# Conditioned residual projection of batched activations by seven-product block matrix multiplication

A Trainium2 kernel in raw Bass, and a series of changes to it. Each change is traced through the code, then its result is given.

The kernel builds one conditioned weight matrix per batch from `w0`, `w1` and a rank-limited term, and multiplies it with that batch's activations. Batch 0 runs as a plain product, and the batches in `FAST` run as seven block products over sums of quarters, listed in `STEPS`. Each fp32 operand of these products is split into a high part by the scalar engine and a low part by the vector engine, and the tensor engine accumulates three products of these parts in PSUM. The sync queue loads activation quarters into six `raw` slots, gpsimd adds quarters by accumulating DMAs, and the scalar and vector engines evacuate the results to `pairs`. Order between engines comes from explicit semaphores: `x_lo` and `p_lo` release operands, `tile_done`, `bank_free` and `block_out` hand PSUM banks over, `ac_done` counts rank results, and `x_stepped` and the `_added` semaphores order the quarter sums.

## The inputs

The reference program's inputs, by name, type and shape:

~~~text
x: float32 [8, 1024, 512]
cond_1024: float32 [8, 512]
L0_cond_base_layer: float32 [512, 512]
L0_cond_w1: float32 [512, 512]
L0_cond_b1: float32 [512]
L0_cond_w2: float32 [512, 8192]
L0_cond_b2: float32 [8192]
L0_cond_ln_g: float32 [512]
L0_cond_ln_b: float32 [512]
L1_cond_weight: float32 [512, 512]
~~~

## The kernel

This version passes the check below. Parts that the changes do not touch are left out, as marked.

~~~python
from contextlib import ExitStack
import concourse.bass as bass
from concourse import mybir
ALU = mybir.AluOpType
ACT = mybir.ActivationFunctionType
F32 = mybir.dt.float32
F32R = mybir.dt.float32r
P = 128
B = 8
T = 1024
D = 512
RANK = 8
KC = D // P
HALVES = 2
TH = T // HALVES
UNITS = 16
STORED = 5
BANKS = 4
RTMP = 2
LN_EPS = 1e-5
D_EPS = 1e-8
YS_SCALE = float(D) ** -0.5
STREAMS = 7
PAIRS = 4
RAW = 6
X_RING = 4
Q_RING = 8
FAST = (1, 2, 3, 4, 5, 6, 7)
STEPS = (("a11", "b11", 0, True), ("a12", "b21", 2, True), ("s2", "t2", 0, False), ("s3", "t3", 2, True),
         ("s1", "t1", 0, False), ("s4", "b22", 0, False), ("a22", "t4", 2, False))
X_QUARTER = {"b11": (0, 0), "b21": (0, 1), "b12": (1, 0), "b22": (1, 1)}
X_LAST = {(0, 0): "t1", (0, 1): "t4", (1, 0): "t3", (1, 1): "b22", "sum": "t2"}
X_HOME = {"b11": (0, 0), "b21": (0, 1), "b22": (1, 1), "t1": (0, 0), "t3": (1, 0), "t4": (0, 1), "t2": "sum"}
X_LOADS = (((1, 0), (0, 0), (0, 1), (1, 1)), ((0, 0), (0, 1), (1, 0), (1, 1)))
Q_HOME = {"a11": (0, 0), "a12": (0, 1), "a22": (1, 1), "s2": (0, 0), "s3": (1, 0), "s4": (0, 1), "s1": "sum"}
ORDER = (1, 3, 0, 5, 6, 7)
NO = {b: i for i, b in enumerate(ORDER)}
FIRST = 3
PAIR = (2, 4)
PAIR_SLOT = {"b11": 0, "b21": 1, "t2": 2, "t3": 3, "t1": 4, "b22": 0, "t4": 1}
PAIR_T = ("b11", "b21", "t2", "t1", "t3", "b22", "t4")
PAIR_S = ("s1", "s3", "s2", "s4")
LATE_AT = {(2, 4): (5, 0), (2, 5): (5, 1), (2, 6): (5, 2), (3, 0): (5, 3), (3, 5): (6, 0), (3, 6): (6, 1),
           (4, 4): (6, 2), (4, 5): (6, 3), (5, 5): (7, 0), (5, 6): (7, 1), (6, 0): (7, 2), (6, 1): (7, 3)}
RIGHT_IN = {2: 5, 3: 6, 5: 7}
W2_AFTER = {(1, 2): 7, ("pair", 1): 5, ("pair", 4): 4}
W2_HOME = (0, 1, 2, 3, 4, 5, 6, 0, 1, 2, 3, 4, 0, 1, 2, 3)
def cond_residual_kernel(nc, xT, condp, w0T, w0n, w1n, wm, w2u, b2q, out):
    ctx = ExitStack()
    with ctx:
        def sb(name, shape, dt=F32):
            return ctx.enter_context(nc.sbuf_tensor(name, shape, dt))
        def sem(name):
            return ctx.enter_context(nc.semaphore(name))
        base = sb("base", [P, STORED, KC, D])
        w0s = sb("w0s", [P, 2, KC, D], F32R)
        qs = sb("qs", [P, Q_RING, 2, D], F32R)
# ... lines 58 to 85 left out
        d_row = nc.dram_tensor("d_row", (P, KC), F32).ap()
# ... lines 87 to 95 left out
        def pair_t(x):
            at = PAIR_SLOT[x]
            return xs[:, at] if at < X_RING else qs[:, 6:8]
        def w0_quarter(i, j):
            return w0raw[:, 2 * j:2 * j + 2, 2 * P * i:2 * P * i + 2 * P]
        s_raw = {"s1": s1_raw, "s3": w0_quarter(1, 0), "s2": w0_quarter(0, 0), "s4": w0_quarter(0, 1)}
        def w1_part(i, j, k):
            return w1s[:, 2 * i + k, 2 * P * j:2 * P * j + 2 * P]
        def pair_block(o, j):
            return base[:, PAIR[0] - 1:PAIR[1]:PAIR[1] - PAIR[0], o, 2 * P * j:2 * P * j + 2 * P]
# ... lines 106 to 109 left out
        tiles = [ctx.enter_context(nc.psum_tensor(f"tile{i}", [P, D], F32)) for i in range(BANKS)]
        acc2 = ctx.enter_context(nc.psum_tensor("acc2", [P, D], F32))
        spare = ctx.enter_context(nc.psum_tensor("spare", [P, D], F32))
        aux = [ctx.enter_context(nc.psum_tensor(f"aux{i}", [P, D], F32)) for i in range(2)]
# ... lines 114 to 173 left out
        ac_done = sem("ac_done")
        p_summed = sem("p_summed")
        p_hi = sem("p_hi")
        p_lo = sem("p_lo")
        x_hi = sem("x_hi")
        x_lo = sem("x_lo")
        x_stepped = sem("x_stepped")
        t3_added = sem("t3_added")
        t1_added = sem("t1_added")
        dts_turned = sem("dts_turned")
        q_stepped = sem("q_stepped")
        block_out = sem("block_out")
        s_stepped = sem("s_stepped")
        s_hi = sem("s_hi")
        s_lo = sem("s_lo")
        t_scaled = sem("t_scaled")
        t_eyed = sem("t_eyed")
        t_stepped = sem("t_stepped")
        t_hi = sem("t_hi")
# ... lines 193 to 196 left out
        EARLY = FIRST * KC
        x_op, q_op, tile_no, act_no, dve_no, x_used, q_used = {}, {}, {}, {}, {}, [], []
        raw_at, raw_loads, raw_after, loads, had, comes_free = {}, {}, {}, [0] * RAW, [None] * RAW, list(range(RAW))
        n_tile, n_act, n_dve = EARLY, EARLY - KC, 0
        for b in range(B):
# ... lines 202 to 216 left out
            else:
                for h in range(HALVES):
                    for cp in range(2):
                        x_op[b, (h, cp)] = len(x_used)
                        x_used.append(n_tile + (h + 1) * KC)
                    for o in range(KC):
                        tile_no[b, h, o] = n_tile + h * KC + o + 1
                        act_no[b, h, o] = n_act + h * KC + o + 1
                for cc in range(KC):
                    q_op[b, cc] = len(q_used)
                    q_used.append(n_tile + HALVES * KC)
                n_tile += HALVES * KC
            n_act += HALVES * KC
            if b in FAST:
                b12, b11, b21, t2, b22, left = comes_free
                homes = {(1, 0): b12, (0, 0): b11, (0, 1): b21, "sum": t2, (1, 1): b22}
                comes_free = [left, t2, b12, b11, b22, b21]
            else:
                homes = {(h, cp): comes_free[2 * h + cp] for h in range(HALVES) for cp in range(2)}
                comes_free = comes_free[4:] + comes_free[:4]
            for home, at in homes.items():
                raw_at[b, home], raw_after[b, home] = at, had[at]
                had[at] = x_op[b, X_LAST[home] if b in FAST else home] + 1
                if home != "sum":
                    loads[at] += 1
                    raw_loads[b, home] = loads[at]
        def x_raw(b, home):
            return raw[raw_at[b, home]]
        def raw_loaded(engine, b, home):
            engine.wait_ge(x_loaded[raw_at[b, home]], 16 * raw_loads[b, home])
        def x_slot(b, x):
            return xs[:, x_op[b, x] % X_RING]
        def q_slot(b, q):
            return qs[:, q_op[b, q] % Q_RING]
        def q_raw(b, home):
            if home == "sum":
                return q_sum[:]
            i, j = home
            return base[:, (b - 1) % STORED, 2 * j:2 * j + 2, 2 * P * i:2 * P * i + 2 * P]
        def late_fast(b):
            return KC * len([f for f in FAST if STORED <= f <= b])
        def keep(b, cc):
            return (b - 1) * KC + cc + 1
# ... lines 260 to 270 left out
        def _(sp):
            def load_w2(unit):
                at = W2_HOME[unit]
                if at in W2_HOME[:unit]:
                    sp.wait_ge(acc2_steps, max(u for u in range(unit) if W2_HOME[u] == at) + 1)
                elif at == 5:
                    sp.wait_ge(h_turned, 1)
                elif at == 6:
                    sp.wait_ge(h_done, 1)
                sp.dma_start(streams[at], w2u[unit]).then_inc(w2_loaded[at], 16)
            def load_x(b, h, cp):
                at = raw_at[b, (h, cp)]
                if raw_after[b, (h, cp)]:
                    sp.wait_ge(x_lo, raw_after[b, (h, cp)])
                else:
                    sp.wait_ge(acc2_steps, UNITS)
                sp.dma_start(raw[at], xT[b, h, cp]).then_inc(x_loaded[at], 16)
            sp.dma_start(cond_prm[:], condp).then_inc(cond_loaded, 16)
            sp.dma_start(w1s[:, 0], w1n[:, 0]).then_inc(w1_loaded[0], 16)
            sp.dma_start(w1s[:, 1], w1n[:, 1]).then_inc(w1_loaded[1], 16)
            sp.dma_start(w0raw[:, 1], w0T[:, 1]).then_inc(w0_loaded[1], 16)
            for kc in range(2, KC):
                sp.dma_start(w1s[:, kc], w1n[:, kc]).then_inc(w1_loaded[kc], 16)
            for kc in range(2, KC):
                sp.dma_start(w0raw[:, kc], w0T[:, kc]).then_inc(w0_loaded[kc], 16)
            sp.dma_start(wms, wm).then_inc(wm_loaded, 16)
            for unit in range(UNITS):
                load_w2(unit)
            sp.wait_ge(mask_ready, 1)
            sp.dma_start(b2s, b2q).then_inc(b2_loaded, 16)
            sp.wait_ge(t_lo, len(PAIR_T))
            sp.dma_start(w0nat, w0n).then_inc(w0n_loaded, 16)
            def store_block(b, name, slot):
                h, oh = int(name[2]) - 1, int(name[1]) - 1
                sp.wait_ge(block_out, dve_no[b, name, 1])
                sp.dma_start(out[b, h, oh], pairs[:, slot]).then_inc(stored[slot], 16)
            for b in range(B):
                quarters = X_LOADS[b not in FAST]
                if b - 2 in FAST and b - 1 in FAST:
                    store_block(b - 2, "c21", 1)
                load_x(b, *quarters[0])
                load_x(b, *quarters[1])
                if b - 1 in FAST:
                    store_block(b - 1, "c11", 0)
                elif b - 2 in FAST:
                    store_block(b - 2, "c21", 1)
                load_x(b, *quarters[2])
                load_x(b, *quarters[3])
                if b - 1 in FAST:
                    store_block(b - 1, "c22", 2)
            if B - 2 in FAST:
                store_block(B - 2, "c21", 1)
            if B - 1 in FAST:
                store_block(B - 1, "c11", 0)
                store_block(B - 1, "c22", 2)
                for m in range(2):
                    sp.wait_ge(block_out, dve_no[B - 1, "c21", m])
                    sp.dma_start(out[B - 1, 0, 1, :, m:m + 1], pairs[:, 1, m:m + 1]).then_inc(stored[1], 16)
            for i in range(PAIRS):
                sp.wait_ge(stored[i], 16 * (B + (i == (1 if B - 1 in FAST else PAIRS - 1))))
        @block.gpsimd
        def _(pool):
            nc.gpsimd.memset(ones[:], 1.0).then_inc(pool_step, 1)
            nc.gpsimd.memset(base[:, 1, 2, 0:2 * P], 0.0).then_inc(pool_step, 1)
            nc.gpsimd.memset(sel3, 0.0).then_inc(pool_step, 1)
            nc.gpsimd.memset(eye4[:], 0.0).then_inc(pool_step, 1)
            pool.wait_ge(pool_step, 4)
            nc.gpsimd.affine_select(out=ident[:], in_=ones[:], compare_op=ALU.is_equal, fill=0.0, base=0,
                                    pattern=[[-1, P]], channel_multiplier=1).then_inc(consts_ready, 1)
            nc.gpsimd.affine_select(out=sel3, in_=sel3, compare_op=ALU.not_equal, fill=1.0, base=0,
                                    pattern=[[-4, 32], [-1, 4]], channel_multiplier=1).then_inc(consts_ready, 1)
            nc.gpsimd.affine_select(out=eye4[:], in_=eye4[:], compare_op=ALU.not_equal, fill=1.0, base=0,
                                    pattern=[[-1, 4], [1, 4]], channel_multiplier=0).then_inc(consts_ready, 1)
            pool.wait_ge(consts_ready, 3)
            for c in range(2):
                for g in range(2):
                    for q in range(2):
                        src = ident[:, q * 64:(q + 1) * 64].rearrange("p (r b) -> p r b", b=B)[:, :, 4 * g:4 * g + 4]
                        dst = perm[:, 2 * c + g].rearrange("p (u v r b) -> p u v r b", u=2, v=2, b=4)
                        for i in range(2):
                            at = dst[:, q, i] if c else dst[:, i, q]
                            nc.gpsimd.tensor_copy(at, src).then_inc(perm_ready, 1)
            def add_t3(b):
                raw_loaded(pool, b, (1, 0))
                nc.gpsimd.dma_start(x_raw(b, (1, 0)), xT[b, 1, 1], accum_op=ALU.add).then_inc(t3_added, 16)
            def add_t1(b):
                pool.wait_ge(x_lo, x_op[b, "b11"] + 1)
                pool.wait_ge(x_stepped, 2 * FAST.index(b) + 1)
                nc.gpsimd.dma_start(x_raw(b, (0, 0)), xT[b, 1, 0], accum_op=ALU.add).then_inc(t1_added, 16)
            def masked(b):
                if b < 4:
                    pool.wait_ge(squared, 1)
                else:
                    pool.wait_ge(squared, 2)
                if b == 2:
                    pool.wait_ge(tile_done, EARLY)
                elif b > 2:
                    pool.wait_ge(ac_done, keep(b - 2, KC - 1))
                nc.gpsimd.tensor_scalar(amk[:, b % 2], asq[:, b // 4].bitcast(F32), mask[:, 0, b % 4:b % 4 + 1], None,
                                        ALU.mult).then_inc(amk_ready, 1)
            pool.wait_ge(mask_ready, 1)
            masked(0)
            masked(1)
            masked(2)
            add_t3(1)
            masked(3)
            add_t1(1)
            add_t3(2)
            masked(4)
            add_t1(2)
            add_t3(3)
            masked(5)
            masked(6)
            add_t1(3)
            add_t3(4)
            masked(7)
            add_t1(4)
            add_t3(5)
            add_t1(5)
            add_t3(6)
            add_t1(6)
            add_t3(7)
            add_t1(7)
        @block.scalar
        def _(act):
            nc.scalar.dma_start(w0raw[:, 0], w0T[:, 0]).then_inc(w0_loaded[0], 16)
            act.wait_ge(pool_step, 1)
            nc.scalar.activation(lns[:, 15, 0:1], ones[:, 0:1], ACT.Sqrt)
            def w0_high(kc):
                act.wait_ge(w0_eyed, kc + 1)
                nc.scalar.copy(w0s[:, 0, kc], w0raw[:, kc]).then_inc(w0_hi, 1)
            def r_high(b, kc):
                act.wait_ge(r_eyed, b * KC + kc + 1)
                rs_free(act, b, kc)
                nc.scalar.copy(rs[:, kc, 0], rtmp[:, kc % RTMP]).then_inc(r_hi, 1)
            def evacuate_base(b, chunks=range(KC)):
                for cc in chunks:
                    act.wait_ge(tile_done, b * KC + cc + 1)
                    nc.scalar.copy(base[:, ORDER[b] - 1, cc, :], tiles[cc][:]).then_inc(bank_free, 1)
            def w1_square(kc):
                act.wait_ge(w1_loaded[kc], 16)
                nc.scalar.activation(w1sq[:, kc], w1s[:, kc], ACT.Square).then_inc(w1sq_ready, 1)
# ... lines 413 to 452 left out
            def t_high(x):
                nc.scalar.copy(pair_t(x)[:, 0], pair_raw[x]).then_inc(t_hi, 1)
            def pair_evacuate(name, j, oh, h):
                for m in range(2):
                    act.wait_ge(pair_done, 2 * j + m + 1)
                    nc.scalar.copy(pair_block(2 * oh + m, h),
                                   tiles[m][:].rearrange("p (g n) -> p g n", g=2)).then_inc(pair_copied, 1)
# ... lines 460 to 475 left out
            act.wait_ge(t_stepped, 9)
            t_high("t3")
            act.wait_ge(t_eyed, 8)
            act.wait_ge(pair_done, 2)
            t_high("b22")
            pair_evacuate("a", 0, 0, 0)
            act.wait_ge(t_stepped, 13)
            act.wait_ge(pair_done, 4)
            t_high("t4")
            r_high(2, 0)
            r_high(2, 1)
            pair_evacuate("b", 2, 1, 0)
            r_high(2, 2)
            r_high(2, 3)
            pair_evacuate("c", 4, 1, 1)
            def x_high(b, x):
                home = X_HOME[x] if b in FAST else x
                if b in FAST and x in ("t2", "t4"):
                    act.wait_ge(x_stepped, 2 * FAST.index(b) + (1 if x == "t2" else 2))
                elif b in FAST and x[0] == "t":
                    act.wait_ge(t3_added if x == "t3" else t1_added, 16 * (FAST.index(b) + 1))
                else:
                    raw_loaded(act, b, home)
                if x_op[b, x] >= X_RING:
                    act.wait_ge(tile_done, x_used[x_op[b, x] - X_RING])
                nc.scalar.copy(x_slot(b, x)[:, 0], x_raw(b, home)).then_inc(x_hi, 1)
            def squared_rows(to, g, bank, n):
                act.wait_ge(perm_done, n)
                nc.scalar.copy(to[:, g], bank[:]).then_inc(squared, 1)
            def q_high(b, q):
                if b == 0:
                    act.wait_ge(tile_done, EARLY - KC + q + 1)
                    src = tiles[q][:]
                elif b in FAST:
                    if Q_HOME[q] == "sum" or q[0] == "s":
                        act.wait_ge(q_stepped, 4 * FAST.index(b) + {"s1": 1, "s3": 2, "s2": 3, "s4": 4}[q])
                    elif b < STORED:
                        act.wait_ge(p_summed, keep(b, KC - 1))
                    else:
# ... lines 515 to 525 left out
            def r_scaled_ahead(b, kc):
                act.wait_ge(r_lo, NO[b] * KC + kc + 1 - RTMP)
                nc.scalar.activation(rtmp[:, kc % RTMP], w1s[:, kc], ACT.Copy,
                                     scale=ys[:, b, kc:kc + 1]).then_inc(r_scaled, 1)
# ... lines 530 to 570 left out
            def keep_late(b, j):
                if (b, j) in LATE_AT:
                    n, cc = LATE_AT[b, j]
                    act.wait_ge(ac_done, keep(n, cc))
                    nc.scalar.copy(base[:, (n - 1) % STORED, cc], ranks[cc][:]).then_inc(late_kept, 1)
            def plain_batch(b):
                n = b + 1
# ... lines 578 to 592 left out
            def store_last_quarter(b):
                act.wait_ge(bank_free, act_no[b, "c12", 1])
                nc.scalar.dma_start(out[b, 1, 0], pairs[:, 3]).then_inc(stored[3], 16)
            def fast_batch(b):
                n = b + 1
                late = RIGHT_IN.get(b)
                keep_late(b - 1, 6)
                if b - 1 not in FAST:
                    x_high(b, "t2")
                    q_high(b, "s1")
                evacuate_block(b, "a", 0, 0, 0)
                x_high(b, "t3")
                q_high(b, "s4")
                q_high(b, "a22")
                keep_late(b, 0)
                if late:
                    r_high(NO[late], 0)
                    r_high(NO[late], 1)
                x_high(b, "t1")
                keep_late(b, 1)
                if late:
                    r_scaled_ahead(late, 2)
                    r_scaled_ahead(late, 3)
                if b == B - 2:
                    q_high(n, "a11")
                    q_high(n, "a12")
                x_high(b, "b22")
                evacuate_block(b, "b", 2, 1, 1)
                if late:
                    r_high(NO[late], 2)
                    r_high(NO[late], 3)
                x_high(b, "t4")
                if n == B:
                    evacuate_block(b, "c", 4, 2, 1)
                    evacuate_block(b, "c12", 5, 3, 0)
                    store_last_quarter(b)
                    return
                if b < B - 2:
                    q_high(n, "a11")
                x_high(n, "b11")
                evacuate_block(b, "c", 4, 2, 1)
                x_high(n, "b21")
                keep_late(b, 4)
                if b < B - 2:
                    q_high(n, "a12")
                evacuate_block(b, "c12", 5, 3, 0)
                store_last_quarter(b)
                x_high(n, "t2")
                q_high(n, "s2")
                q_high(n, "s3")
                q_high(n, "s1")
                keep_late(b, 5)
                if n in RIGHT_IN and b > 1:
                    r_scaled_ahead(RIGHT_IN[n], 0)
                    r_scaled_ahead(RIGHT_IN[n], 1)
# ... lines 648 to 653 left out
        def _(dve):
            small = [0]
            def step(instruction):
                small[0] += 1
                instruction.then_inc(ln_step, 1)
                dve.wait_ge(ln_step, small[0])
            turn = [0]
            def d_next(instruction):
                turn[0] += 1
                instruction.then_inc(d_step, 1)
                dve.wait_ge(d_step, turn[0])
            def row(i, n=KC * B):
                return lns[:, i, 0:n]
            def by_chunk(i):
                return lns[:, i].rearrange("p (k b) -> p k b", k=KC)
            def turned(i):
                return aux[0][:, i * P:(i + 1) * P].rearrange("p (k c) -> p k c", k=KC)[:, :, 0:B]
            def over_chunks(i):
                return lns[:, i, 0:B].rearrange("p (k b) -> p k b", k=1).to_broadcast([P, KC, B])
            def over_partitions(i):
                return row(i, B).rearrange("p (b o) -> p b o", o=1)
# ... lines 675 to 689 left out
            nc.vector.tensor_reduce(over_partitions(13), row(5).rearrange("p (k b) -> p b k", k=KC),
                                    mybir.AxisListType.X, ALU.add).then_inc(sum_done, 1)
            def add_two(kc):
                dve.wait_ge(w0_loaded[kc], 16)
                blk = w0raw[:, kc, kc * P:(kc + 1) * P]
                nc.vector.scalar_tensor_tensor(blk, ident[:], 2.0, blk, ALU.mult, ALU.add).then_inc(w0_eyed, 1)
            def w0_low(kc):
                dve.wait_ge(w0_hi, kc + 1)
# ... lines 698 to 710 left out
            def r_eye(b, kc):
                n = b * KC + kc
                slot = rtmp[:, kc % RTMP]
                dve.wait_ge(r_scaled, n - KC + 1)
                blk = slot[:, kc * P:(kc + 1) * P]
                nc.vector.scalar_tensor_tensor(blk, ident[:], dinv[:, ORDER[b], kc:kc + 1], blk, ALU.mult,
                                               ALU.add).then_inc(r_eyed, 1)
            def r_low(b, kc):
                dve.wait_ge(r_hi, b * KC + kc + 1)
                nc.vector.tensor_tensor(rs[:, kc, 1], rtmp[:, kc % RTMP], rs[:, kc, 0].bitcast(F32),
                                        ALU.subtract).then_inc(r_lo, 1)
# ... lines 722 to 753 left out
            nc.vector.tensor_tensor(ae[:, :, 0:B], by_chunk(9), prm[:, 2].to_broadcast([P, KC, B]),
                                    ALU.add).then_inc(ae_ready, 1)
            w0_low(2)
            r_low(0, 2)
# ... lines 758 to 778 left out
            nc.vector.tensor_tensor(by_chunk(11), turned(2), prm[:, 0].to_broadcast([P, KC, B]),
                                    ALU.add).then_inc(z_ready, 1)
            dve.wait_ge(h_ready, 1)
            dve.wait_ge(consts_ready, 3)
# ... lines 783 to 790 left out
            nc.vector.tensor_reduce(mask[:, 0], sel3.rearrange("p q b -> p b q"), mybir.AxisListType.X,
                                    ALU.add).then_inc(mask_ready, 1)
            nc.vector.tensor_scalar(dts_neg[:], dts[:], -1.0, None, ALU.mult).then_inc(dts_turned, 1)
            dve.wait_ge(dts_turned, 1)
            def t_low(x):
                dve.wait_ge(t_hi, PAIR_T.index(x) + 1)
                nc.vector.tensor_tensor(pair_t(x)[:, 1], pair_raw[x], pair_t(x)[:, 0].bitcast(F32),
                                        ALU.subtract).then_inc(t_lo, 1)
            def pair_eyes(x, i):
                for k in range(2):
                    for g, batch in enumerate(PAIR):
                        blk = pair_raw[x][:, k, 2 * P * g + P * k:2 * P * g + P * k + P]
                        nc.vector.scalar_tensor_tensor(blk, ident[:], dinv[:, batch, 2 * i + k:2 * i + k + 1], blk,
                                                       ALU.mult, ALU.add).then_inc(t_eyed, 1)
            def pair_less(x, i, j, what):
                for k in range(2):
# ... lines 807 to 811 left out
            def pair_add(name, j, copied, oh, h):
                for m in range(2):
# ... lines 814 to 816 left out
                    nc.vector.tensor_tensor(to, tiles[2 + m][:].rearrange("p (g n) -> p g n", g=2), to,
                                            ALU.add).then_inc(pair_added, 1)
            nc.vector.tensor_tensor(s1_raw, w0_quarter(1, 0), w0_quarter(1, 1), ALU.add).then_inc(s_stepped, 1)
            nc.vector.tensor_tensor(w0_quarter(1, 0), w0_quarter(1, 0), w0_quarter(0, 0),
                                    ALU.subtract).then_inc(s_stepped, 1)
# ... lines 822 to 851 left out
            t_low("t4")
            dve.wait_ge(t_lo, len(PAIR_T))
            r_build(2)
            pair_add("c22", 3, 4, 1, 1)
            def fix_first(cc):
                dve.wait_ge(w0n_loaded, 16)
                blk = w0nat[:, cc, cc * P:(cc + 1) * P]
                nc.vector.scalar_tensor_tensor(blk, ident[:], 2.0, blk, ALU.mult, ALU.add).then_inc(first_fixed, 1)
                dve.wait_ge(first_fixed, 3 * cc + 1)
                dve.wait_ge(d_spread, 16)
                blk = w0nat[:, cc].rearrange("p (k q) -> p k q", k=KC)
                nc.vector.tensor_tensor(blk, d_rows_all.rearrange("p (q k) -> p k q", k=KC), blk,
                                        ALU.mult).then_inc(first_fixed, 1)
                dve.wait_ge(first_fixed, 3 * cc + 2)
                dve.wait_ge(bank_free, cc + 1)
                nc.vector.tensor_tensor(base[:, 0, cc], base[:, 0, cc], w0nat[:, cc], ALU.add).then_inc(first_fixed, 1)
            def x_low(b, x):
                home = X_HOME[x] if b in FAST else x
                dve.wait_ge(x_hi, x_op[b, x] + 1)
                nc.vector.tensor_tensor(x_slot(b, x)[:, 1], x_raw(b, home), x_slot(b, x)[:, 0].bitcast(F32),
                                        ALU.subtract).then_inc(x_lo, 1)
            def x_sums(b):
                x_sums_first(b)
                x_sums_last(b)
            def x_sums_first(b):
                if raw_after[b, "sum"]:
                    dve.wait_ge(x_lo, raw_after[b, "sum"])
                raw_loaded(dve, b, (0, 0))
                dve.wait_ge(t3_added, 16 * (FAST.index(b) + 1))
                nc.vector.tensor_tensor(x_raw(b, "sum"), x_raw(b, (1, 0)), x_raw(b, (0, 0)),
                                        ALU.add).then_inc(x_stepped, 1)
            def x_sums_last(b):
                dve.wait_ge(x_stepped, 2 * FAST.index(b) + 1)
                dve.wait_ge(x_lo, x_op[b, "b21"] + 1)
                nc.vector.tensor_tensor(x_raw(b, (0, 1)), x_raw(b, (0, 1)), x_raw(b, "sum"),
                                        ALU.add).then_inc(x_stepped, 1)
            def q_sums_first(b):
                if b < STORED:
                    dve.wait_ge(p_summed, keep(b, KC - 1))
                a11, a21, a22 = [q_raw(b, k) for k in ((0, 0), (1, 0), (1, 1))]
                nc.vector.tensor_tensor(q_raw(b, "sum"), a22, a21, ALU.subtract).then_inc(q_stepped, 1)
                nc.vector.tensor_tensor(a21, a11, a21, ALU.subtract).then_inc(q_stepped, 1)
            def q_sums_last(b):
                n = 4 * FAST.index(b)
                a11, a12 = q_raw(b, (0, 0)), q_raw(b, (0, 1))
                dve.wait_ge(q_stepped, n + 1)
                nc.vector.scalar_tensor_tensor(a11, q_raw(b, "sum"), -1.0, a11, ALU.mult,
                                               ALU.subtract).then_inc(q_stepped, 1)
                dve.wait_ge(q_stepped, n + 3)
                nc.vector.scalar_tensor_tensor(a12, a12, -1.0, a11, ALU.mult,
                                               ALU.subtract).then_inc(q_stepped, 1)
# ... lines 903 to 908 left out
            dve.wait_ge(acc2_steps, UNITS)
            nc.vector.tensor_tensor(ab, acc2[:], b2s, ALU.add).then_inc(ab_ready, 1)
            dve.wait_ge(a_hi, 2)
            nc.vector.tensor_tensor(asp[64:128, :], ab[64:128, :], asp[64:128, :].bitcast(F32),
# ... lines 913 to 918 left out
            dve.wait_ge(c_halved, 1)
            nc.vector.tensor_tensor(ct, aux[1][0:64, :], c_part, ALU.add).then_inc(c_step, 1)
            dve.wait_ge(c_hi, 1)
            nc.vector.tensor_tensor(csp[64:128, :], ct, csp[0:64, :].bitcast(F32), ALU.subtract).then_inc(c_lo, 1)
            fix_first(1)
            x_low(0, (0, 0))
            x_low(0, (0, 1))
            def p_sum(b, cc):
                if b == ORDER[0]:
                    dve.wait_ge(first_fixed, 3 * cc + 3)
                dve.wait_ge(ac_done, keep(b, cc))
                if b in PAIR:
                    dve.wait_ge(pair_copied, 8)
                    dve.wait_ge(pair_added, 6)
                else:
                    dve.wait_ge(bank_free, NO[b] * KC + cc + 1)
                nc.vector.tensor_tensor(base[:, b - 1, cc, :], ranks[cc][:], base[:, b - 1, cc, :],
                                        ALU.add).then_inc(p_summed, 1)
            def q_low(b, q):
                dve.wait_ge(p_hi, q_op[b, q] + 1)
                to, hi = q_slot(b, q)[:, 1], q_slot(b, q)[:, 0].bitcast(F32)
                if b in FAST:
                    src = q_raw(b, Q_HOME[q])
                    to, hi = [a.rearrange("p (k n) -> p k n", k=2) for a in (to, hi)]
                else:
                    src = tiles[q][:] if b == 0 else base[:, b - 1, q, :]
                nc.vector.tensor_tensor(to, src, hi, ALU.subtract).then_inc(p_lo, 1)
            def finish_block(b, name, j, part, slot, oh):
                for m in range(2):
                    dve.wait_ge(tile_done, tile_no[b, j, m])
                    dve.wait_ge(bank_free, act_no[b, part, m])
                    to = pairs[:, slot, m]
                    o = 2 * oh + m
                    by = dts_neg if name == "c22" else dts
                    nc.vector.scalar_tensor_tensor(to, tiles[2 + m][:], by[:, b, o:o + 1], to, ALU.mult,
                                                   ALU.add).then_inc(block_out, 1)
            for cc in range(KC):
                q_low(0, cc)
            def plain_batch(b):
                n = b + 1
                x_low(b, (1, 0))
                x_low(b, (1, 1))
                fix_first(2)
                fix_first(3)
                for cc in range(KC):
                    p_sum(n, cc)
                q_sums_first(n)
                q_low(n, "a11")
                q_low(n, "a12")
                q_sums_last(n)
                x_low(n, "b11")
                x_low(n, "b21")
                x_sums(n)
                q_low(n, "s2")
                q_low(n, "s3")
                for cc in range(KC):
                    p_sum(n + 1, cc)
            def fast_pair(b):
                n = b + 1
                if b < B - 2:
                    if n >= STORED:
                        dve.wait_ge(late_kept, late_fast(n))
                    q_low(n, "a11")
                x_low(n, "b11")
                x_sums_first(n)
                if b < B - 2:
                    q_sums_first(n)
                finish_block(b, "c22", 3, "c", 2, 1)
                x_low(n, "b21")
                x_sums_last(n)
                if b < B - 2:
                    q_low(n, "a12")
                    q_sums_last(n)
                if (b, 5) in LATE_AT:
                    x_low(n, "t2")
                    q_low(n, "s2")
                    q_low(n, "s3")
                    q_low(n, "s1")
                    finish_block(b, "c21", 6, "b", 1, 1)
                else:
                    finish_block(b, "c21", 6, "b", 1, 1)
                    x_low(n, "t2")
                    q_low(n, "s2")
                    q_low(n, "s3")
                    q_low(n, "s1")
            def fast_batch(b):
                n = b + 1
                late = RIGHT_IN.get(b)
                if b - 1 not in FAST:
                    x_low(b, "t2")
                    q_low(b, "s1")
                if b == 2:
                    for cc in range(KC):
                        p_sum(3, cc)
                if late:
                    r_eye(NO[late], 0)
                    r_eye(NO[late], 1)
                    r_low(NO[late], 0)
                    r_low(NO[late], 1)
                finish_block(b, "c11", 1, "a", 0, 0)
                x_low(b, "t3")
                if late:
                    r_eye(NO[late], 2)
                    r_eye(NO[late], 3)
                x_low(b, "t1")
                if late:
                    r_low(NO[late], 2)
                    r_low(NO[late], 3)
                q_low(b, "s4")
                q_low(b, "a22")
                if b == 2:
                    for cc in range(KC):
                        p_sum(4, cc)
                if b == B - 2:
                    dve.wait_ge(late_kept, late_fast(n))
                    q_sums_first(n)
                    q_low(n, "a11")
                    q_low(n, "a12")
                    q_sums_last(n)
                x_low(b, "b22")
                x_low(b, "t4")
                if n < B:
                    fast_pair(b)
                    return
                finish_block(b, "c22", 3, "c", 2, 1)
                finish_block(b, "c21", 6, "b", 1, 1)
            for b in range(B):
                if b in FAST:
                    fast_batch(b)
                else:
                    plain_batch(b)
        @block.tensor
        def _(pe):
            pe.wait_ge(pool_step, 1)
            def warm_up(n):
                for _ in range(n):
                    nc.tensor.matmul(tiles[BANKS - 1][:, 0:P], ones[:], ones[:], start=True, stop=True)
            def narrow(at, small, wide, ready=None):
                for kc in range(KC):
                    if ready:
                        pe.wait_ge(ready, kc + 1)
                    for g in range(KC):
                        last = nc.tensor.matmul(aux[1][32 * g:32 * g + 32, at * P:(at + 1) * P], small[:, kc],
                                                wide[:, kc, g * P:(g + 1) * P], start=kc == 0, stop=kc == KC - 1,
                                                skip_group_check=True)
# ... lines 1064 to 1124 left out
            def rank_tile(b, cc, start=True):
                pe.wait_ge(amk_ready, b + 1)
                return nc.tensor.matmul((ranks[cc] if b else tiles[cc])[:], amk[:, b % 2, cc * P:(cc + 1) * P],
                                        csq[:, b // 4], start=start, stop=True)
            def rank(b, cc):
                rank_free(b, cc)
                rank_tile(b, cc).then_inc(ac_done, 1)
            def late_base(b, cc):
                rank_free(b, cc)
                cols = slice(cc * P, (cc + 1) * P)
                for kc in range(KC):
                    if cc == 0:
                        pe.wait_ge(r_lo, NO[b] * KC + kc + 1)
                    for u, v in ((0, 0), (0, 1), (1, 0)):
                        last = nc.tensor.matmul(ranks[cc][:], w0s[:, u, kc, cols], rs[:, kc, v],
                                                start=kc == 0 and (u, v) == (0, 0), stop=False)
                if cc == KC - 1:
                    last.then_inc(r_used, 3)
                rank_tile(b, cc, start=False).then_inc(ac_done, 1)
            def permute(bank, which, rows):
                nc.tensor.matmul(bank[:], perm[:, which], rows, start=True, stop=True).then_inc(perm_done, 1)
# ... lines 1146 to 1176 left out
            def pair_product(between):
                copied = {2: 0, 4: 2, 5: 4}
                added = {3: 0, 6: 2}
                for j, (q, x, bank, opens) in enumerate(STEPS):
                    pe.wait_ge(t_lo, PAIR_T.index(x) + 1)
                    if q[0] == "s":
                        pe.wait_ge(s_lo, PAIR_S.index(q) + 1)
                    for m in range(2):
                        if j < 2:
# ... lines 1186 to 1241 left out
            def bank_ready(b, j, m):
                at = j + m
                if b == 0:
                    pe.wait_ge(p_lo, at + 1)
                elif b - 1 in FAST:
                    pe.wait_ge(*((bank_free, act_no[b - 1, "c12", at]) if at < 2
                                 else (block_out, dve_no[b - 1, "c21", at - 2])))
                else:
                    pe.wait_ge(bank_free, act_no[b - 1, 1, at])
            def plain_batch(b):
                n = b + 1
                for h in range(HALVES):
                    for o in range(KC):
# ... lines 1255 to 1259 left out
                        for cc in range(KC):
                            if o == 0:
                                pe.wait_ge(x_lo, x_op[b, (h, cc // 2)] + 1)
                                if h == 0:
                                    pe.wait_ge(p_lo, q_op[b, cc] + 1)
                            for u, v in ((0, 0), (0, 1), (1, 0)):
                                last = nc.tensor.matmul(tiles[o][:], q_slot(b, cc)[:, u, cols],
                                                        x_slot(b, (h, cc // 2))[:, v, cc % 2],
                                                        start=cc == 0 and (u, v) == (0, 0),
                                                        stop=cc == KC - 1 and (u, v) == (1, 0))
                        last.then_inc(tile_done, 1)
                        rank(h + 1, o)
            given = {2: "a", 3: "c11", 4: "b", 5: "c", 6: "c22"}
            def fast_batch(b):
                n = b + 1
                for j, (q, x, bank, opens) in enumerate(STEPS):
                    pe.wait_ge(x_lo, x_op[b, x] + 1)
                    pe.wait_ge(p_lo, q_op[b, q] + 1)
                    for m in range(2):
                        if j < 2:
                            bank_ready(b, bank, m)
                        elif bank == 0:
                            pe.wait_ge(bank_free, act_no[b, given[j], m])
                        else:
                            pe.wait_ge(block_out, dve_no[b, given[j], m])
                        for k in range(2):
                            cols = slice(k * 2 * P + m * P, k * 2 * P + (m + 1) * P)
                            for u, v in ((0, 0), (0, 1), (1, 0)):
                                last = nc.tensor.matmul(tiles[bank + m][:], q_slot(b, q)[:, u, cols],
                                                        x_slot(b, x)[:, v, k],
                                                        start=opens and k == 0 and (u, v) == (0, 0),
                                                        stop=k == 1 and (u, v) == (1, 0), skip_group_check=True)
                        last.then_inc(tile_done, 1)
                    if b == 1 and j >= len(STEPS) - KC:
                        rank(3, j - len(STEPS) + KC)
                    elif b == 2 and j < KC:
                        rank(4, j)
                    if (b, j) in LATE_AT:
                        late_base(*LATE_AT[b, j])
            for b in range(B):
                if b in FAST:
                    fast_batch(b)
                else:
                    plain_batch(b)
def kernel(**inputs):
    import numpy as np
    import concourse.bacc as bacc
    from concourse.bass_utils import run_bass_kernel_spmd
    def chunked(a):
        return np.ascontiguousarray(a.reshape(KC, P, -1).transpose(1, 0, 2))
    def columns(a):
        return np.ascontiguousarray(a.reshape(KC, P).T)
# ... lines 1312 to 1330 left out
    aps = {k: nc.dram_tensor(f"in_{k}", v.shape, F32, kind="ExternalInput").ap() for k, v in arrays.items()}
    out = nc.dram_tensor("out", (B, HALVES, 2, P, 2, TH), F32, kind="ExternalOutput").ap()
# ... lines 1333 to 1336 left out
~~~

## The check

Each version is built for the chip and then run in the instruction-level simulator with its race detector on. The run must end, and the outputs must be finite and agree with the reference within bounds. A version can fail by a data race (a PSUM bank conflict among them), a semaphore race, a deadlock, NaN or inf, wrong values, a read of memory that it has not written, or a refusal by the build. The simulator fills memory that was never written with NaN and refuses most reads of bytes that still belong to an earlier tile.

## Change 1, to the kernel above

~~~diff
--- before.py
+++ after.py
@@ -40,8 +40,8 @@
 PAIR_SLOT = {"b11": 0, "b21": 1, "t2": 2, "t3": 3, "t1": 4, "b22": 0, "t4": 1}
 PAIR_T = ("b11", "b21", "t2", "t1", "t3", "b22", "t4")
 PAIR_S = ("s1", "s3", "s2", "s4")
-LATE_AT = {(2, 4): (5, 0), (2, 5): (5, 1), (2, 6): (5, 2), (3, 0): (5, 3), (3, 5): (6, 0), (3, 6): (6, 1),
-           (4, 4): (6, 2), (4, 5): (6, 3), (5, 5): (7, 0), (5, 6): (7, 1), (6, 0): (7, 2), (6, 1): (7, 3)}
+LATE_AT = {(2, 5): (5, 0), (2, 6): (5, 1), (3, 0): (5, 2), (3, 1): (5, 3), (3, 5): (6, 0), (3, 6): (6, 1),
+           (4, 5): (6, 2), (4, 6): (6, 3), (5, 5): (7, 0), (5, 6): (7, 1), (6, 0): (7, 2), (6, 1): (7, 3)}
 RIGHT_IN = {2: 5, 3: 6, 5: 7}
 W2_AFTER = {(1, 2): 7, ("pair", 1): 5, ("pair", 4): 4}
 W2_HOME = (0, 1, 2, 3, 4, 5, 6, 0, 1, 2, 3, 4, 0, 1, 2, 3)
@@ -374,8 +374,8 @@
             masked(2)
             add_t3(1)
             masked(3)
+            add_t3(2)
             add_t1(1)
-            add_t3(2)
             masked(4)
             add_t1(2)
             add_t3(3)
~~~

The change moves several `late_base` calls to later steps through `LATE_AT`, and issues `add_t3(2)` before `add_t1(1)` on the gpsimd queue. Two things are to be checked: whether each `late_base` result in `ranks` is copied out by a matching `keep_late` in the order that `ac_done` counts, and whether `t3_added` reaching 16 can only mean that the DMA of `add_t3(1)` has landed.

The new `LATE_AT` holds twelve keys at steps 0, 1, 5 and 6, met in the order (5, 0) to (7, 3). Sixteen `rank` calls for batches 1 to 4 come before them, so these results raise `ac_done` to 17 through 28. The scalar `fast_batch` calls `keep_late` for steps 0, 1, 4 and 5 of its own batch and step 6 of the one before, waiting for the same `keep(n, cc)` values in the same order. This place holds.

`add_t3(1)` and `add_t3(2)` each raise `t3_added` by 16. Between them stand only `masked(3)`, with waits on `squared` and on `ac_done` at 4, and the load of batch 2's quarter (1, 0), which waits for `x_lo` at 4. Neither depends on `x_sums_first(1)`. `add_t1(1)`, whose `x_stepped` wait does, now stands behind `add_t3(2)`.

Both DMAs can therefore be in flight together. The Trainium skill's page "DMA: Bandwidth & Descriptors" says that engines post their increments independently, so 16 can mix both transfers. `x_sums_first(1)` may read a quarter whose addition has not landed.

Verdict: it fails with a semaphore race.

Result: the version failed with a semaphore race.

~~~text
SemaphoreRace: DVE (I-1327) waits for semaphore $186 t3_added >= 16, which can be met by Pool (I-244) (incremented it to 16) and also by Pool (I-249) (incremented it to 32): on hardware the wait may pass after either.
~~~

## Change 2, to the kernel above

~~~diff
--- before.py
+++ after.py
@@ -1037,10 +1037,18 @@
                     q_sums_last(n)
                 x_low(b, "b22")
                 x_low(b, "t4")
-                if n < B:
+                if n in FAST:
                     fast_pair(b)
                     return
+                if n < B:
+                    q_low(n, 0)
+                    q_low(n, 1)
                 finish_block(b, "c22", 3, "c", 2, 1)
+                if n < B:
+                    x_low(n, (0, 0))
+                    q_low(n, 2)
+                    q_low(n, 3)
+                    x_low(n, (0, 1))
                 finish_block(b, "c21", 6, "b", 1, 1)
             for b in range(B):
                 if b in FAST:
@@ -1268,7 +1276,10 @@
                                                         start=cc == 0 and (u, v) == (0, 0),
                                                         stop=cc == KC - 1 and (u, v) == (1, 0))
                         last.then_inc(tile_done, 1)
-                        rank(h + 1, o)
+                        if h == 0:
+                            rank(n, o)
+                        elif h == 1:
+                            rank(n + 1, o)
             given = {2: "a", 3: "c11", 4: "b", 5: "c", 6: "c22"}
             def fast_batch(b):
                 n = b + 1
@@ -1290,10 +1301,6 @@
                                                         start=opens and k == 0 and (u, v) == (0, 0),
                                                         stop=k == 1 and (u, v) == (1, 0), skip_group_check=True)
                         last.then_inc(tile_done, 1)
-                    if b == 1 and j >= len(STEPS) - KC:
-                        rank(3, j - len(STEPS) + KC)
-                    elif b == 2 and j < KC:
-                        rank(4, j)
                     if (b, j) in LATE_AT:
                         late_base(*LATE_AT[b, j])
             for b in range(B):
~~~

The change gives `fast_batch` a path for a following plain batch, writes the ranks of `plain_batch` relative to `n`, and drops the `rank` calls from the tensor engine's `fast_batch`. Two things are to be checked: whether the `n in FAST` branch leaves the vector order intact for every batch, and whether `ac_done` still receives every increment that `p_sum` and `masked` wait for.

In the vector `fast_batch`, `n` runs from 2 to 8 while `FAST` holds 1 to 7 and `B` is 8. So `n in FAST` and `n < B` agree for every batch, and the new `if n < B` blocks after the return never execute. The vector order is intact.

In `plain_batch(0)`, `n` is 1, so `rank(n, o)` and `rank(n + 1, o)` give the eight increments for batches 1 and 2. The removed calls gave the eight for batches 3 and 4. `ac_done` thus rests at 8 until `late_base(5, 0)`, which follows step 4 of batch 2.

The vector `fast_batch(2)` begins with `p_sum(3, 0)`, which waits for `keep(3, 0)`, that is 9. Fourteen `x_low` calls precede it; the fifteenth, `x_low(2, "t3")`, stands behind it. Step 3 of batch 2 on the tensor engine needs that fifteenth increment of `x_lo`, and step 4 lies behind step 3. Each engine waits for the other. A second circle lies further on: `late_base(5, 0)` needs `masked(5)`, which waits for `ac_done` at 12.

Verdict: it deadlocks.

Result: the version deadlocked.

~~~text
DeadlockException: Deadlock detected!
simulate(): machine quiescent with 6 timeline(s) still parked — deadlock:
  Core 0: DVE waits for PE, PE waits for DVE.
  Core 0: DVE is stuck at I-1416 (EventSemaphore, just before kernel.py:935): ac_done (Sem179) is 8 and must be >= 9. PE I-2648 (Matmult, kernel.py:1135) would add 1, but comes 39 instructions after I-2600, where PE is stuck; 11 more instructions would add to it.
  Core 0: PE is stuck at I-2600 (EventSemaphore, just before kernel.py:1299): x_lo (Sem184) is 14 and must be >= 15. DVE I-1442 (TensorTensor, kernel.py:871) would add 1, but comes 16 instructions after I-1416, where DVE is stuck; 38 more instructions would add to it.
[cut]
~~~

## Change 3, to the kernel above

This one passes the check and is taken as given; later changes start from it.

~~~diff
--- before.py
+++ after.py
@@ -40,8 +40,8 @@
 PAIR_SLOT = {"b11": 0, "b21": 1, "t2": 2, "t3": 3, "t1": 4, "b22": 0, "t4": 1}
 PAIR_T = ("b11", "b21", "t2", "t1", "t3", "b22", "t4")
 PAIR_S = ("s1", "s3", "s2", "s4")
-LATE_AT = {(2, 4): (5, 0), (2, 5): (5, 1), (2, 6): (5, 2), (3, 0): (5, 3), (3, 5): (6, 0), (3, 6): (6, 1),
-           (4, 4): (6, 2), (4, 5): (6, 3), (5, 5): (7, 0), (5, 6): (7, 1), (6, 0): (7, 2), (6, 1): (7, 3)}
+LATE_AT = {(2, 5): (5, 0), (2, 6): (5, 1), (3, 0): (5, 2), (3, 1): (5, 3), (3, 5): (6, 0), (3, 6): (6, 1),
+           (4, 5): (6, 2), (4, 6): (6, 3), (5, 5): (7, 0), (5, 6): (7, 1), (6, 0): (7, 2), (6, 1): (7, 3)}
 RIGHT_IN = {2: 5, 3: 6, 5: 7}
 W2_AFTER = {(1, 2): 7, ("pair", 1): 5, ("pair", 4): 4}
 W2_HOME = (0, 1, 2, 3, 4, 5, 6, 0, 1, 2, 3, 4, 0, 1, 2, 3)
@@ -180,6 +180,7 @@
         x_stepped = sem("x_stepped")
         t3_added = sem("t3_added")
         t1_added = sem("t1_added")
+        t4_added = sem("t4_added")
         dts_turned = sem("dts_turned")
         q_stepped = sem("q_stepped")
         block_out = sem("block_out")
@@ -230,13 +231,13 @@
             if b in FAST:
                 b12, b11, b21, t2, b22, left = comes_free
                 homes = {(1, 0): b12, (0, 0): b11, (0, 1): b21, "sum": t2, (1, 1): b22}
-                comes_free = [left, t2, b12, b11, b22, b21]
+                comes_free = [left, b12, b11, t2, b22, b21]
             else:
                 homes = {(h, cp): comes_free[2 * h + cp] for h in range(HALVES) for cp in range(2)}
                 comes_free = comes_free[4:] + comes_free[:4]
             for home, at in homes.items():
                 raw_at[b, home], raw_after[b, home] = at, had[at]
-                had[at] = x_op[b, X_LAST[home] if b in FAST else home] + 1
+                had[at] = x_op[b, ("t4" if home == "sum" else X_LAST[home]) if b in FAST else home] + 1
                 if home != "sum":
                     loads[at] += 1
                     raw_loads[b, home] = loads[at]
~~~

## Change 4, on top of change 3

~~~diff
--- before.py
+++ after.py
@@ -25,7 +25,7 @@
 RAW = 6
 X_RING = 4
 Q_RING = 8
-FAST = (1, 2, 3, 4, 5, 6, 7)
+FAST = tuple(range(1, B))
 STEPS = (("a11", "b11", 0, True), ("a12", "b21", 2, True), ("s2", "t2", 0, False), ("s3", "t3", 2, True),
          ("s1", "t1", 0, False), ("s4", "b22", 0, False), ("a22", "t4", 2, False))
 X_QUARTER = {"b11": (0, 0), "b21": (0, 1), "b12": (1, 0), "b22": (1, 1)}
@@ -356,8 +356,12 @@
                 nc.gpsimd.dma_start(x_raw(b, (1, 0)), xT[b, 1, 1], accum_op=ALU.add).then_inc(t3_added, 16)
             def add_t1(b):
                 pool.wait_ge(x_lo, x_op[b, "b11"] + 1)
-                pool.wait_ge(x_stepped, 2 * FAST.index(b) + 1)
+                pool.wait_ge(x_stepped, FAST.index(b) + 1)
                 nc.gpsimd.dma_start(x_raw(b, (0, 0)), xT[b, 1, 0], accum_op=ALU.add).then_inc(t1_added, 16)
+            def add_t4(b):
+                pool.wait_ge(x_lo, x_op[b, "b21"] + 1)
+                pool.wait_ge(x_stepped, FAST.index(b) + 1)
+                nc.gpsimd.dma_start(x_raw(b, (0, 1)), x_raw(b, "sum"), accum_op=ALU.add).then_inc(t4_added, 16)
             def masked(b):
                 if b < 4:
                     pool.wait_ge(squared, 1)
@@ -375,23 +379,30 @@
             masked(2)
             add_t3(1)
             masked(3)
+            add_t3(2)
             add_t1(1)
-            add_t3(2)
+            add_t4(1)
             masked(4)
             add_t1(2)
+            add_t4(2)
             add_t3(3)
             masked(5)
             masked(6)
             add_t1(3)
+            add_t4(3)
             add_t3(4)
             masked(7)
             add_t1(4)
+            add_t4(4)
             add_t3(5)
             add_t1(5)
+            add_t4(5)
             add_t3(6)
             add_t1(6)
+            add_t4(6)
             add_t3(7)
             add_t1(7)
+            add_t4(7)
         @block.scalar
         def _(act):
             nc.scalar.dma_start(w0raw[:, 0], w0T[:, 0]).then_inc(w0_loaded[0], 16)
@@ -491,10 +502,10 @@
             pair_evacuate("c", 4, 1, 1)
             def x_high(b, x):
                 home = X_HOME[x] if b in FAST else x
-                if b in FAST and x in ("t2", "t4"):
-                    act.wait_ge(x_stepped, 2 * FAST.index(b) + (1 if x == "t2" else 2))
+                if b in FAST and x == "t2":
+                    act.wait_ge(x_stepped, FAST.index(b) + 1)
                 elif b in FAST and x[0] == "t":
-                    act.wait_ge(t3_added if x == "t3" else t1_added, 16 * (FAST.index(b) + 1))
+                    act.wait_ge({"t1": t1_added, "t3": t3_added, "t4": t4_added}[x], 16 * (FAST.index(b) + 1))
                 else:
                     raw_loaded(act, b, home)
                 if x_op[b, x] >= X_RING:
@@ -871,20 +882,12 @@
                 dve.wait_ge(x_hi, x_op[b, x] + 1)
                 nc.vector.tensor_tensor(x_slot(b, x)[:, 1], x_raw(b, home), x_slot(b, x)[:, 0].bitcast(F32),
                                         ALU.subtract).then_inc(x_lo, 1)
-            def x_sums(b):
-                x_sums_first(b)
-                x_sums_last(b)
-            def x_sums_first(b):
+            def x_sum(b):
                 if raw_after[b, "sum"]:
                     dve.wait_ge(x_lo, raw_after[b, "sum"])
                 raw_loaded(dve, b, (0, 0))
                 dve.wait_ge(t3_added, 16 * (FAST.index(b) + 1))
                 nc.vector.tensor_tensor(x_raw(b, "sum"), x_raw(b, (1, 0)), x_raw(b, (0, 0)),
-                                        ALU.add).then_inc(x_stepped, 1)
-            def x_sums_last(b):
-                dve.wait_ge(x_stepped, 2 * FAST.index(b) + 1)
-                dve.wait_ge(x_lo, x_op[b, "b21"] + 1)
-                nc.vector.tensor_tensor(x_raw(b, (0, 1)), x_raw(b, (0, 1)), x_raw(b, "sum"),
                                         ALU.add).then_inc(x_stepped, 1)
             def q_sums_first(b):
                 if b < STORED:
@@ -969,7 +972,7 @@
                 q_sums_last(n)
                 x_low(n, "b11")
                 x_low(n, "b21")
-                x_sums(n)
+                x_sum(n)
                 q_low(n, "s2")
                 q_low(n, "s3")
                 for cc in range(KC):
@@ -981,12 +984,11 @@
                         dve.wait_ge(late_kept, late_fast(n))
                     q_low(n, "a11")
                 x_low(n, "b11")
-                x_sums_first(n)
+                x_sum(n)
                 if b < B - 2:
                     q_sums_first(n)
                 finish_block(b, "c22", 3, "c", 2, 1)
                 x_low(n, "b21")
-                x_sums_last(n)
                 if b < B - 2:
                     q_low(n, "a12")
                     q_sums_last(n)
~~~

The change forms `t4` by an accumulating gpsimd DMA, `add_t4`, in place of `x_sums_last`, counts `x_stepped` once per batch, and issues `add_t3(2)` before `add_t1(1)`. Two things are to be checked: whether the `sum` slot of `raw` stays unchanged until `add_t4` has read it, and whether each `t3_added` threshold can be reached only by the DMAs of the batches it names.

`x_sum(b)` writes the `sum` slot and raises `x_stepped` once, and `add_t4(b)` waits for `FAST.index(b) + 1` before reading it. `x_high(b, "t4")` waits for `t4_added`, and `x_low(b, "t4")` follows through `x_hi`. The slot's next writer, `x_sum(b + 1)`, waits for the `x_lo` count of that `x_low`, because `had` stores `"t4"` for `sum`. The slot stays unchanged until the DMA has read it.

For `t3_added`, `x_sum(1)` waits for 16. On gpsimd `add_t3(1)` is followed by `masked(3)`, which waits for `squared` and `ac_done` at 4, and then by `add_t3(2)`. The latter's own wait is for a load into slot 3 that is released by `x_lo` at 4, a count from batch 0. Nothing here requires `x_sum(1)` to have passed; `add_t1(1)`, which waits for `x_stepped`, comes only afterwards.

Two DMAs of 16 increments can thus share the semaphore in flight. By the Trainium skill's page "DMA: Bandwidth & Descriptors", early engine completions of the second can fill the count of the first, so `x_sum(1)` may add a half-landed quarter.

Verdict: it fails with a semaphore race.

Result: the version failed with a semaphore race.

~~~text
SemaphoreRace: DVE (I-1348) waits for semaphore $186 t3_added >= 16, which can be met by Pool (I-244) (incremented it to 16) and also by Pool (I-249) (incremented it to 32): on hardware the wait may pass after either.
~~~

## Change 5, on top of change 3

~~~diff
--- before.py
+++ after.py
@@ -25,7 +25,7 @@
 RAW = 6
 X_RING = 4
 Q_RING = 8
-FAST = (1, 2, 3, 4, 5, 6, 7)
+FAST = tuple(range(1, B))
 STEPS = (("a11", "b11", 0, True), ("a12", "b21", 2, True), ("s2", "t2", 0, False), ("s3", "t3", 2, True),
          ("s1", "t1", 0, False), ("s4", "b22", 0, False), ("a22", "t4", 2, False))
 X_QUARTER = {"b11": (0, 0), "b21": (0, 1), "b12": (1, 0), "b22": (1, 1)}
@@ -356,8 +356,12 @@
                 nc.gpsimd.dma_start(x_raw(b, (1, 0)), xT[b, 1, 1], accum_op=ALU.add).then_inc(t3_added, 16)
             def add_t1(b):
                 pool.wait_ge(x_lo, x_op[b, "b11"] + 1)
-                pool.wait_ge(x_stepped, 2 * FAST.index(b) + 1)
+                pool.wait_ge(x_stepped, FAST.index(b) + 1)
                 nc.gpsimd.dma_start(x_raw(b, (0, 0)), xT[b, 1, 0], accum_op=ALU.add).then_inc(t1_added, 16)
+            def add_t4(b):
+                pool.wait_ge(x_lo, x_op[b, "b21"] + 1)
+                pool.wait_ge(x_stepped, FAST.index(b) + 1)
+                nc.gpsimd.dma_start(x_raw(b, (0, 1)), x_raw(b, "sum"), accum_op=ALU.add).then_inc(t4_added, 16)
             def masked(b):
                 if b < 4:
                     pool.wait_ge(squared, 1)
@@ -376,22 +380,29 @@
             add_t3(1)
             masked(3)
             add_t1(1)
+            add_t4(1)
             add_t3(2)
             masked(4)
             add_t1(2)
+            add_t4(2)
             add_t3(3)
             masked(5)
             masked(6)
             add_t1(3)
+            add_t4(3)
             add_t3(4)
             masked(7)
             add_t1(4)
+            add_t4(4)
             add_t3(5)
             add_t1(5)
+            add_t4(5)
             add_t3(6)
             add_t1(6)
+            add_t4(6)
             add_t3(7)
             add_t1(7)
+            add_t4(7)
         @block.scalar
         def _(act):
             nc.scalar.dma_start(w0raw[:, 0], w0T[:, 0]).then_inc(w0_loaded[0], 16)
@@ -491,10 +502,10 @@
             pair_evacuate("c", 4, 1, 1)
             def x_high(b, x):
                 home = X_HOME[x] if b in FAST else x
-                if b in FAST and x in ("t2", "t4"):
-                    act.wait_ge(x_stepped, 2 * FAST.index(b) + (1 if x == "t2" else 2))
+                if b in FAST and x == "t2":
+                    act.wait_ge(x_stepped, FAST.index(b) + 1)
                 elif b in FAST and x[0] == "t":
-                    act.wait_ge(t3_added if x == "t3" else t1_added, 16 * (FAST.index(b) + 1))
+                    act.wait_ge({"t1": t1_added, "t3": t3_added, "t4": t4_added}[x], 16 * (FAST.index(b) + 1))
                 else:
                     raw_loaded(act, b, home)
                 if x_op[b, x] >= X_RING:
@@ -871,20 +882,12 @@
                 dve.wait_ge(x_hi, x_op[b, x] + 1)
                 nc.vector.tensor_tensor(x_slot(b, x)[:, 1], x_raw(b, home), x_slot(b, x)[:, 0].bitcast(F32),
                                         ALU.subtract).then_inc(x_lo, 1)
-            def x_sums(b):
-                x_sums_first(b)
-                x_sums_last(b)
-            def x_sums_first(b):
+            def x_sum(b):
                 if raw_after[b, "sum"]:
                     dve.wait_ge(x_lo, raw_after[b, "sum"])
                 raw_loaded(dve, b, (0, 0))
                 dve.wait_ge(t3_added, 16 * (FAST.index(b) + 1))
                 nc.vector.tensor_tensor(x_raw(b, "sum"), x_raw(b, (1, 0)), x_raw(b, (0, 0)),
-                                        ALU.add).then_inc(x_stepped, 1)
-            def x_sums_last(b):
-                dve.wait_ge(x_stepped, 2 * FAST.index(b) + 1)
-                dve.wait_ge(x_lo, x_op[b, "b21"] + 1)
-                nc.vector.tensor_tensor(x_raw(b, (0, 1)), x_raw(b, (0, 1)), x_raw(b, "sum"),
                                         ALU.add).then_inc(x_stepped, 1)
             def q_sums_first(b):
                 if b < STORED:
@@ -969,7 +972,7 @@
                 q_sums_last(n)
                 x_low(n, "b11")
                 x_low(n, "b21")
-                x_sums(n)
+                x_sum(n)
                 q_low(n, "s2")
                 q_low(n, "s3")
                 for cc in range(KC):
@@ -981,12 +984,11 @@
                         dve.wait_ge(late_kept, late_fast(n))
                     q_low(n, "a11")
                 x_low(n, "b11")
-                x_sums_first(n)
+                x_sum(n)
                 if b < B - 2:
                     q_sums_first(n)
                 finish_block(b, "c22", 3, "c", 2, 1)
                 x_low(n, "b21")
-                x_sums_last(n)
                 if b < B - 2:
                     q_low(n, "a12")
                     q_sums_last(n)
~~~

The change forms `t4` by an accumulating gpsimd DMA, `add_t4`, issued after each `add_t1`, in place of `x_sums_last`, and counts `x_stepped` once per batch. Two things are to be checked: whether every wait on `x_stepped` matches the single increment per batch in `x_sum`, and whether the `sum` slot and quarter `(0, 1)` of `raw` are untouched by others while `add_t4` is in flight.

`x_sum` raises `x_stepped` once for each of the batches 1 to 7, so the count after batch `b` is `b`, which equals `FAST.index(b) + 1`. `add_t1`, `add_t4` and `x_high` for `"t2"` all wait for exactly that value. `x_sums_last`, which gave the second increment, is removed together with its wait.

`add_t4(b)` reads `sum` and accumulates into (0, 1). It waits for `x_lo` after `b21`, so both splits of the raw quarter are finished, and for the `x_sum` that wrote `sum`. Meanwhile `t2` is only read from `sum`. `x_high(b, "t4")` waits for `t4_added` at `16 * (FAST.index(b) + 1)`, and `x_low(b, "t4")` follows it. The next `load_x` into the quarter's slot and the next `x_sum` into `sum` both wait for that `x_low`.

`add_t4(b + 1)` waits for `x_low(b + 1, "b21")`, which stands behind `x_low(b, "t4")`, so only one increment of `t4_added` is outstanding. `add_t3(b + 1)` stays behind `add_t1(b)`, hence behind the `t3_added` wait of `x_sum(b)`. The counts for which `add_t4(b)` waits come from `x_sum(b)` and `x_low(b, "b21")`, both ahead of `x_sum(b + 1)` on the vector queue, so holding back `add_t3(b + 1)` closes no circle.

Verdict: it passes the check.

Result: the version passed the check.
